# A change to a kernel

A Trainium2 kernel in raw Bass. Each change is traced through the code before it is run; then its result is given, and at the end why.

## The inputs

From the reference program:

~~~python
kernel_name = 'mk_vit_tower_cls_d1_tok_img1024_r4_2d10aa'
~~~

The reference program's inputs, by name, type and shape:

~~~text
x: float32 [8, 256, 64, 2]
cls_tok: float32 [1, 1, 256]
L0_tok_log_dt: float32 [256]
L0_tok_inv_A_real: float32 [256, 64]
L0_tok_A_imag: float32 [256, 64]
L0_tok_B_ri: float32 [256, 64, 2]
L0_attn_W_kqv: float32 [768, 256]
L0_attn_W_proj: float32 [256, 256]
L0_attn_q_norm_w: float32 [16]
L0_attn_k_norm_w: float32 [16]
L0_ffn_ln1_g: float32 [256]
L0_ffn_ln1_b: float32 [256]
L0_ffn_ln2_g: float32 [256]
L0_ffn_ln2_b: float32 [256]
L0_ffn_wq: float32 [256, 256]
L0_ffn_bq: float32 [256]
L0_ffn_wk: float32 [256, 256]
L0_ffn_bk: float32 [256]
L0_ffn_wv: float32 [256, 256]
L0_ffn_bv: float32 [256]
L0_ffn_wo: float32 [256, 256]
L0_ffn_bo: float32 [256]
L0_ffn_gate_w: float32 [256, 8]
L0_ffn_gate_b: float32 [8]
L0_ffn_w1: float32 [8, 256, 1024]
L0_ffn_b1: float32 [8, 1024]
L0_ffn_w2: float32 [8, 1024, 256]
L0_ffn_b2: float32 [8, 256]
~~~

## The kernel

This version passes the check below. Parts that the changes do not touch are left out, as marked.

~~~python
from contextlib import ExitStack
import numpy as np
import concourse.bass as bass
from concourse import mybir
F32 = mybir.dt.float32
BF16 = mybir.dt.bfloat16
I32 = mybir.dt.int32
U32 = mybir.dt.uint32
ALU = mybir.AluOpType
ACT = mybir.ActivationFunctionType
AX = mybir.AxisListType.X
P = 128
B = 8
SEQ = 256
T = SEQ + 1
C = 256
HEADS = 16
D = C // HEADS
NS = 64
KC = C // P
TILES = 2 + B * SEQ // P
PARTS = 6
KS = PARTS * D
GROUPS = HEADS // 4
E = 8
F = 1024
FC = F // P
SLOT_TILES = 24
SLOTS = SLOT_TILES * P
ROW = 2 * C + 1
NEG = -1.0e30
NO_ROW = 1 << 20
AB, AA = 64, 4
CH = 4
EXP_MIN, EXP_MAX = -87.3, 88.7
ROUND = 1.5 * 2.0 ** 23
LN2_HIGH = 355.0 / 512
LN2_LOW = float(np.log(2)) - LN2_HIGH
HC = 32
def constants():
# ... lines 41 to 52 left out
    own = np.zeros((P, HEADS, D))
    own[:HEADS] = (h[:, None] == h[None, :])[:, :, None]
    cols["own"] = own.reshape(P, -1)
    valid = np.ones((P, TILES))
# ... lines 57 to 59 left out
    cols["prefer"] = np.tile(E - np.arange(E), (P, TILES))
    cols["full"] = np.tile(P * np.arange(TILES - 1), (P, E))
    cols["tile_no"] = np.tile(np.repeat(np.arange(SLOT_TILES), E), (P, 1))
# ... lines 63 to 71 left out
    halfs["identb"] = np.eye(P)
    halfs["mask_q"] = np.where(p[None, :] > p[:, None], NEG, 0.0)
    halfs["mask_k"] = np.where(p[:, None] > p[None, :], NEG, 0.0)
    selc = np.zeros((P, HEADS))
    for part in range(3):
        selc[32 * part + h, h] = 1
    halfs["selc"] = selc
    halfs["sel"] = np.repeat(selc[:, :, None], P, 2).reshape(P, -1)
    atb, off = {}, 0
    for k, v in halfs.items():
# ... lines 82 to 90 left out
def after(eng, semaphore, value):
    if not (isinstance(value, int) and value <= 0):
        eng.wait_ge(semaphore, value)
def col(x, n=1):
    return slice(x, x + n) if isinstance(x, int) else bass.ds(x, n)
def over(ap, axis, n):
    v = ap.unsqueeze(axis)
    shape = list(v.shape)
    shape[axis] = n
    return v.broadcast_to(shape)
class Layer:
    def __init__(self, name, causal):
        self.name, self.causal = name, causal
        self.s_front, self.s_out = (1, 5) if causal else (7, 1)
        self.s_norm = 1 if causal else 4
        self.s_square, self.s_high = (6, 11) if causal else (20, 10)
def bass_vit_tower(nc, A, out, at, atb, n_table, n_tableb):
    ctx = ExitStack()
    with ctx:
        def sb(name, shape, dt=F32, where=None):
            return (where or ctx).enter_context(nc.sbuf_tensor(name, shape, dt))
        def sem(name):
            return ctx.enter_context(nc.semaphore(name))
        psT = ctx.enter_context(nc.psum_tensor("psT", [P, 4, 512], F32))
        bank4 = ctx.enter_context(nc.psum_tensor("bank4", [P, 512], F32))
        bank5 = ctx.enter_context(nc.psum_tensor("bank5", [P, 512], F32))
        bank6 = ctx.enter_context(nc.psum_tensor("bank6", [P, 512], F32))
        bank7 = ctx.enter_context(nc.psum_tensor("bank7", [P, 512], F32))
        x_seq = nc.dram_tensor("x_seq", [B, SEQ, C], F32, kind="Internal").ap()
        v_cls = [nc.dram_tensor(f"v_cls{n}", [B, C], F32, kind="Internal").ap() for n in range(2)]
        x_sorted = nc.dram_tensor("x_sorted", [SLOTS, ROW], F32, kind="Internal").ap()
# ... lines 122 to 132 left out
        def tab(name, parts=P):
            o, n = at[name]
            return table[0:parts, o:o + n]
# ... lines 136 to 155 left out
        def tabb(name, parts=P):
            o, n = atb[name]
            return tableb[0:parts, o:o + n]
# ... lines 159 to 162 left out
        QT = [sb(f"QT{n}", [KS, HEADS, T], BF16, att) for n in range(2)]
        KT = [sb(f"KT{n}", [KS, HEADS, T], BF16, att) for n in range(2)]
        QTc = sb("QTc", [KS, HEADS, B], BF16, att)
        KTc = sb("KTc", [KS, HEADS, B], BF16, att)
        QZ = sb("QZ", [KS, HEADS, 31], BF16, att)
        KZ = sb("KZ", [KS, HEADS, 31], BF16, att)
        VA = [sb(f"VA{n}", [P, 2, HEADS, 32], F32, att) for n in range(2)]
        VC = sb("VC", [HEADS, B, D], F32, att)
        VB = sb("VB", [P, HEADS, 32], F32, att)
        NM = sb("NM", [P, 2, HEADS], F32, att)
        NR = sb("NR", [P, 2, HEADS], F32, att)
        MS = sb("MS", [P, 2, 3, 32], BF16, att)
        NMC = sb("NMC", [HEADS, 1], F32, att)
        NRC = sb("NRC", [HEADS, 1], F32, att)
        MC = sb("MC", [HEADS, 1], BF16, att)
        M3 = [sb(f"M3{n}", [KS, T], BF16, att) for n in range(2)]
        EC = sb("EC", [P, T], F32, att)
# ... lines 180 to 189 left out
        vt = sb("vt", [P, 2, C], F32, att)
        qk = sb("qk", [P, 2, 2 * C], F32, att)
        ya = sb("ya", [P, 2, 2 * C], F32, att)
        yb = sb("yb", [P, 2, 2 * C], F32, att)
        ss = sb("ss", [P, 64], F32, att)
        msq = sb("msq", [P, 64], F32, att)
        root0 = sb("root0", [P, 64], F32, att)
        tmp = sb("tmp", [P, 64], F32, att)
        KSt = sb("KSt", [P, 2, HEADS, PARTS, D], BF16, att)
        QSt = sb("QSt", [P, 2, HEADS, PARTS, D], BF16, att)
        NPT = 8
        PT = [sb(f"PT{n}", [P, 2, T], F32, att) for n in range(NPT)]
        OT = sb("OT", [P, GROUPS, T], F32, att)
        OTc = sb("OTc", [P, GROUPS, B], F32, att)
        RZ = sb("RZ", [P, HEADS], F32, att)
        ON = sb("ON", [P, 2, C], F32, att)
        ONT = sb("ONT", [P, 4, P], F32, att)
# ... lines 207 to 212 left out
        GP = 3
# ... lines 214 to 230 left out
        XB = 4
# ... lines 232 to 244 left out
        cleared = sem("cleared"); z_done = sem("z_done"); zi_done = sem("zi_done")
        layers = []
        for name, causal in (("a", True), ("b", False)):
            L = Layer(name, causal)
            L.in_w = sem(name + "_in_w"); L.in_wo = sem(name + "_in_wo"); L.in_vec = sem(name + "_in_vec"); L.stat = sem(name + "_stat")
            L.mv = sem(name + "_mv"); L.rstd = sem(name + "_rstd"); L.hn = sem(name + "_hn")
            L.hnT_ps = sem(name + "_hnT_ps"); L.hnT = sem(name + "_hnT"); L.kq_ps = sem(name + "_kq_ps")
            L.qk = sem(name + "_qk"); L.v_ps = sem(name + "_v_ps"); L.v = sem(name + "_v"); L.va = sem(name + "_va")
            L.parts = sem(name + "_parts"); L.rest = sem(name + "_rest")
            L.kt_ps = sem(name + "_kt_ps"); L.qt_ps = sem(name + "_qt_ps"); L.kt = sem(name + "_kt")
# ... lines 255 to 264 left out
            if causal:
                L.rc = sem(name + "_rc"); L.turn = sem(name + "_turn"); L.root = sem(name + "_root")
            else:
                L.ck_ps = sem(name + "_ck_ps"); L.ck = sem(name + "_ck")
                L.stat_a = sem(name + "_stat_a"); L.mv_a = sem(name + "_mv_a"); L.rstd_a = sem(name + "_rstd_a")
                L.x2 = sem(name + "_x2"); L.hb = sem(name + "_hb")
            layers.append(L)
        r_stat = sem("r_stat"); r_mv = sem("r_mv"); r_rstd = sem("r_rstd")
        r_res = sem("r_res"); r_hn = sem("r_hn"); r_hb = sem("r_hb"); r_gn = sem("r_gn")
# ... lines 274 to 282 left out
        def settle(eng):
            eng.sem_inc(passed, 1)
        def store_rows(eng, n):
            eng.wait_ge(x_sb, 2 * CH - 1 + n)
            for j in range(4):
                for a in range(AA):
                    lane = 32 * j + B * a
                    eng.dma_start(
                        x_seq[:, n * P + 32 * j:n * P + 32 * (j + 1), a * AB:(a + 1) * AB],
                        xs_sb[lane:lane + B, n, :, :, :].rearrange("c q g b -> c (q g) b"),
                    ).then_inc(x_stored[n], 16)
        def load_rows(eng, n):
            eng.wait_ge(x_stored[n], 16 * 4 * AA)
            eng.dma_start(rows[:, 2:TILES, C:2 * C].rearrange("p (c j) f -> p c j f", j=2)[:, :, n, :],
                          x_seq[:, n * P:(n + 1) * P, :].rearrange("c p f -> p c f")).then_inc(x_loaded, 16)
        block = ctx.enter_context(nc.Block())
        @block.sync
        def _(sp):
# ... lines 301 to 304 left out
            for n in range(SLOT_TILES):
                sp.dma_start(x_sorted[n * P:(n + 1) * P, :], pad).then_inc(pad_stored, 16)
            sp.wait_ge(pad_stored, 16 * SLOT_TILES)
            sp.dma_start(rows_i[:, :, 2 * C:ROW], A["out_row"].unsqueeze(2), allow_slow_non_contiguous=True).then_inc(in_cls, 16)
            sp.dma_start(rows[0:B, 0, C:2 * C], A["cls"]).then_inc(in_cls, 16)
            sp.dma_start(lnv[:, :], A["lnv"]).then_inc(in_ln, 16)
            sp.dma_start(gate_in[:, :, :], A["gate_w"].rearrange("(k p) e -> p k e", p=P)).then_inc(in_ln, 16)
            for e in range(E):
                sp.dma_start(w1a[:, e, :], A["w1"][e, 0:P, :]).then_inc(in_w1, 16)
            sp.wait_ge(z_done, CH)
            sp.wait_ge(zi_done, CH)
            sp.dma_start(tableb[:, :], A["tableb"]).then_inc(in_tabb, 16)
            for n, L in enumerate(layers):
                if n:
                    sp.wait_ge(layers[0].v, B + 1)
                    sp.wait_ge(layers[0].turn, 14 * (B + 1))
                sp.dma_start(wqkv[:, :, :], A["wqkv"][n].rearrange("(k p) f -> p k f", p=P)).then_inc(L.in_w, 16)
                sp.dma_start(vecs[:, :], A["vecs"][n]).then_inc(L.in_vec, 16)
                if n:
                    sp.wait_ge(layers[0].h, B + 1)
                sp.dma_start(wout[:, :, :], A["wout"][n].rearrange("(k p) f -> p k f", p=P)).then_inc(L.in_wo, 16)
                if n == 0:
                    store_rows(sp, 0)
                    load_rows(sp, 0)
                sp.wait_ge(L.v, 1)
                sp.dma_start(v_cls[n].rearrange("b (h d) -> b h d", d=D), vt[0:B, 0, :].rearrange("p (h d) -> p h d", d=D)).then_inc(L.v_out, 16)
                sp.wait_ge(L.v_out, 16)
                sp.dma_start(VC[:, :, :], v_cls[n].rearrange("b (h d) -> h b d", d=D)).then_inc(L.vc, 16)
            L = layers[1]
            sp.wait_ge(L.h, B + 1)
            sp.wait_ge(L.otc, B)
# ... lines 336 to 348 left out
        def bank(n):
            return {4: bank4, 5: bank5, 6: bank6, 7: bank7}[n]
        def tile_x(c, j):
            return rows[:, col(2 * c + j), C:2 * C].rearrange("p o f -> p (o f)")
        def tile_n(c, j):
            return rows[:, col(2 * c + j), 0:C].rearrange("p o f -> p (o f)")
        def q_from(L, i):
            return 1 + i * P if L.causal else 0
        def score_ps(L, h, j):
            if L.causal:
                return bank(5 + h % 2)[:, j * (1 + P):j * (1 + P) + 1 + (j + 1) * P]
            return bank(5 + h % 2)[:, j * SEQ:(j + 1) * SEQ]
        def score_t_ps(L, h, i):
            if L.causal:
                return psT[:, h % 4, i * SEQ:i * SEQ + SEQ - i * P]
            return psT[:, 2 * (h % 2) + i, 0:T]
        def weights(L, h, i):
            if L.causal:
                return PT[h % NPT][:, :, :].rearrange("p i q -> p (i q)")[:, i * SEQ:i * SEQ + SEQ - i * P]
            return PT[h % NPT][:, i, 0:T]
        def expert_tiles(eng, one):
            for n in range(XB):
                one(eng, 0, n)
            with eng.Fori(1, SLOT_TILES // XB - 1) as m:
                for n in range(XB):
                    one(eng, m, n)
            for n in range(XB):
                one(eng, SLOT_TILES // XB - 1, n)
        def expert_of(eng, s):
            return eng.value_load(ex[0:1, col(s)], min_val=0, max_val=E - 1)
        def pe_turn_tokens(pe, L, c):
            pe.wait_ge(L.hn if L.causal else L.hb, 2 * c + 2)
            for j in range(2):
                for k in range(KC):
                    mm = pe.transpose(bank7[:, (2 * j + k) * P:(2 * j + k + 1) * P], hn[:, j, k * P:(k + 1) * P], ident)
            mm.then_inc(L.hnT_ps, 1)
        def pe_keys_queries(pe, L, c, j):
            if j == 0:
                pe.wait_ge(L.hnT, c + 1)
            else:
                pe.wait_ge(L.qk, 2 * c + 1)
            for k in range(KC):
                mm = pe.matmul(bank7[:, :], hnT[:, 2 * j + k, :], wqkv[:, k, 0:2 * C], start=(k == 0), stop=(k == KC - 1))
            mm.then_inc(L.kq_ps, 1)
        def pe_v(pe, L, c):
            for j in range(2):
                for k in range(KC):
                    mm = pe.matmul(bank7[:, j * C:(j + 1) * C], hnT[:, 2 * j + k, :], wqkv[:, k, 2 * C:3 * C],
                                   start=(k == 0), stop=(k == KC - 1), skip_group_check=True)
            mm.then_inc(L.v_ps, 1)
        def pe_stacks(pe, L, c, steps=range(4)):
# ... lines 400 to 428 left out
        def pe_class_scores(pe, L, c, buf):
            if not L.causal:
                for j in range(2):
                    for h in range(HEADS):
                        mm = pe.matmul(bank7[:, j * HEADS + h:j * HEADS + h + 1], QT[buf][:, h, 1 + j * P:1 + (j + 1) * P],
                                       KT[buf][:, h, 0:1], start=True, stop=True, skip_group_check=True)
                mm.then_inc(L.ck_ps, 1)
        def pe_class_queries(pe, L, c, buf):
            pe.wait_ge(L.mx, 32 * c)
            n = 1 if L.causal else T
            for h in range(HEADS):
                mm = pe.matmul(bank5[0:HEADS, 0:n], QZ[:, h, HEADS - 1 - h:2 * HEADS - 1 - h], KT[buf][:, h, 0:n],
                               start=(h == 0), stop=(h == HEADS - 1))
            mm.then_inc(L.scq_ps, 1)
        def pe_turn_maxima(pe, L, c):
            pe.wait_ge(L.ms, 4 * c)
            pv = bank6[:, :].bitcast(BF16)
            for j in range(2):
                mm = pe.transpose(pv[0:KS, j * P:(j + 1) * P], MS[:, j, :, :].rearrange("p a h -> p (a h)"), identb)
            mm.then_inc(L.m3_ps, 1)
        def pe_class_keys(pe, L, c, buf):
            pe.wait_ge(L.m3, c)
            pe.wait_ge(L.mc, 6 * c)
            pe.wait_ge(L.vb, 2 * c - 1)
            for h in range(HEADS):
                pe.matmul(bank7[0:HEADS, 0:T], KZ[:, h, HEADS - 1 - h:2 * HEADS - 1 - h], QT[buf][:, h, :],
                          start=(h == 0), stop=False)
            pe.matmul(bank7[0:HEADS, 0:T], tabb("selc", KS), M3[buf][:, :], start=False, stop=True).then_inc(L.sck_ps, 1)
# ... lines 457 to 486 left out
        def pe_turn_out(pe, L, c, j):
            if j == 0:
                pe.wait_ge(L.ot_raw, GROUPS * c)
            else:
                pe.wait_ge(L.on, 4 * (c - 1) + 2)
            for g in range(GROUPS):
                mm = pe.transpose(bank7[:, g * P:(g + 1) * P], OT[:, g, 1 + j * P:1 + (j + 1) * P], ident)
            mm.then_inc(L.to_ps, 1)
        def pe_turn_on(pe, L, c):
            pe.wait_ge(L.on, 4 * c)
            for j in range(2):
                for k in range(KC):
                    mm = pe.transpose(bank7[:, (2 * j + k) * P:(2 * j + k + 1) * P], ON[:, j, k * P:(k + 1) * P], ident)
            mm.then_inc(L.onT_ps, 1)
        def pe_project(pe, L, c):
            pe.wait_ge(L.onT, c)
            for j in range(2):
                for k in range(KC):
                    mm = pe.matmul(bank7[:, j * C:(j + 1) * C], ONT[:, 2 * j + k, :], wout[:, k, :],
                                   start=(k == 0), stop=(k == KC - 1), skip_group_check=True)
            mm.then_inc(L.pj_ps, 1)
        def pe_fronts(pe, L):
            pe_turn_tokens(pe, L, 0)
            pe_keys_queries(pe, L, 0, 0)
            pe_keys_queries(pe, L, 0, 1)
            pe.wait_ge(L.qk, 2)
            pe_v(pe, L, 0)
            pe.wait_ge(L.v, 1)
# ... lines 515 to 518 left out
            pe_keys_queries(pe, L, 1, 1)
            pe.wait_ge(L.qk, 4)
            pe_v(pe, L, 1)
            if L.causal:
                pe_stacks(pe, L, 0)
        def pe_round(pe, L, k, buf, value=True, score=True, front=True, back=True):
# ... lines 525 to 531 left out
            for h in range(HEADS):
# ... lines 533 to 551 left out
                if front and h == L.s_front + 3:
                    pe.wait_ge(L.qk, 2 * (k + 2) + 2)
                    pe_v(pe, L, k + 2)
                if back and h == L.s_out:
# ... lines 556 to 580 left out
        def score_heads(h):
            return range(max(h - 4, 0) * 8 // 5 if h < 14 else HEADS, min(max(h - 3, 0) * 8 // 5, HEADS))
        def rounds(eng, L, one):
            one(eng, L, 0, 0, value=False, back=False)
            one(eng, L, 1, 1, back=False)
            with eng.Fori(0, 2) as m:
                one(eng, L, 2 * m + 2, 0)
                one(eng, L, 2 * m + 3, 1)
            one(eng, L, 6, 0)
            one(eng, L, 7, 1, front=False)
            one(eng, L, 8, 0, front=False, score=False)
            one(eng, L, 9, 1, front=False, score=False, value=False)
# ... lines 593 to 634 left out
        def pe_sorted_turn(pe, m, n):
            pe.wait_ge(m_x[n], 16 * m + 16)
            for k in range(KC):
                mm = pe.transpose(bank(5 + n % 2)[:, k * P:(k + 1) * P], xst[n][:, k * P:(k + 1) * P], ident)
            mm.then_inc(m_xT_ps, 1)
        def pe_hidden(pe, s, n):
            pe.wait_ge(m_w, 2 * s + 2)
            pe.wait_ge(m_xT, s + 1)
            after(pe, m_midT, FC * (s - 1))
            for f in range(FC):
                for k in range(KC):
                    mm = pe.matmul(psT[:, 2 * (n % 2) + f // 4, (f % 4) * P:(f % 4 + 1) * P],
                                   w1s[n % 2][:, 2 * k + f // 4, (f % 4) * P:(f % 4 + 1) * P],
                                   xT[n % 2][:, k, :], start=(k == 0), stop=(k == KC - 1), skip_group_check=True)
                if f % 4 == 3:
                    mm.then_inc(m_midT_ps, 1)
        def pe_result(pe, s, n):
            e = expert_of(pe, s)
            after(pe, m_yb, s - 1)
            for k in range(FC):
                pe.wait_ge(m_midT, FC * s + k + 1)
                mm = pe.matmul(bank(4 + 3 * (n % 2))[:, 0:C], midT[n % 2][:, k // 4, k % 4, :],
                               w2[:, bass.ds(e, 1), k, :].rearrange("p o f -> p (o f)"),
                               start=(k == 0), stop=(k == FC - 1))
            mm.then_inc(m_y_ps, 1)
        def pe_expert_tile(pe, m, n):
            s = XB * m + n
            if not (isinstance(s, int) and s == SLOT_TILES - 1):
                pe_sorted_turn(pe, m + (n + 1) // XB, (n + 1) % XB)
            pe_hidden(pe, s, n)
            if not (isinstance(s, int) and s == 0):
                pe_result(pe, s - 1, (n - 1) % XB)
        def pe_experts(pe):
            pe.wait_ge(r_ex, 1)
            pe.wait_ge(r_slot, 1)
            pe.wait_ge(in_w1, 32 * E)
            pe.wait_ge(in_w2, 16 * E)
            pe_sorted_turn(pe, 0, 0)
            expert_tiles(pe, pe_expert_tile)
            pe_result(pe, SLOT_TILES - 1, XB - 1)
        def heads_of(y, kq):
            return y[:, :, kq * C:(kq + 1) * C].rearrange("p j (h d) -> p j h d", d=D)
        def act_tokens(act, L, c):
            act.wait_ge(L.hnT_ps, c + 1)
            act.activation(hnT[:, :, :].rearrange("p k q -> p (k q)"), bank7[:, :], ACT.Copy).then_inc(L.hnT, 1)
        def act_keys_queries(act, L, c, j):
            if L.causal:
                act.wait_ge(L.kq_ps, 2 * c + j + 1)
                if j == 0:
                    after(act, L.turn, 14 * c - 12)
                    after(act, L.rc, c)
                act.activation(qk[:, j, :], bank7[:, :], ACT.Copy).then_inc(L.qk, 1)
        def act_v(act, L, c):
            if L.causal:
                act.wait_ge(L.v_ps, c + 1)
                after(act, L.va, c)
                if isinstance(c, int) and c == 1:
                    act.wait_ge(L.v_out, 16)
                act.activation(vt[:, :, :].rearrange("p j f -> p (j f)"), bank7[:, :], ACT.Copy).then_inc(L.v, 1)
        def act_square(act, L, c):
            if L.causal:
                act.wait_ge(L.turn, 14 * c + 3)
                act.activation(yb[:, :, :], ya[:, :, :], ACT.Square).then_inc(L.root, 1)
        def act_root(act, L, c):
            if L.causal:
                act.wait_ge(L.turn, 14 * c + 5)
                act.activation(root0[:, :], msq[:, :], ACT.Ln).then_inc(L.root, 1)
                act.wait_ge(L.root, 3 * c + 2)
                act.activation(root0[:, :], root0[:, :], ACT.Exp, scale=-0.5).then_inc(L.root, 1)
        def act_high(act, L, c, kq):
            if kq == 0:
                act.wait_ge(L.turn if L.causal else L.qk, 14 * c + 14 if L.causal else 2 * c + 2)
                after(act, L.kt_ps, 4 * c)
                after(act, L.qt_ps, 4 * c)
                if L.causal and isinstance(c, int) and c == 0:
                    act.wait_ge(x_loaded, 32)
            st = (KSt, QSt)[kq]
            act.activation(st[:, :, :, 0, :], heads_of(ya if L.causal else qk, kq), ACT.Copy).then_inc(L.parts, 1)
        def act_mid(act, L, c, kq):
            st = (KSt, QSt)[kq]
            act.wait_ge(L.rest, 8 * c + kq + 1)
            act.activation(st[:, :, :, 3 if kq == 0 else 1, :], heads_of(yb, kq), ACT.Copy).then_inc(L.parts, 1)
        def act_stacks(act, L, c, buf, steps=range(4)):
            for s in steps:
                j, h0 = s // 2, 8 * (s % 2)
                act.wait_ge(L.kt_ps, 4 * c + s + 1)
                if s == 0:
                    after(act, L.st_ps, HEADS * (c - 2))
                    if isinstance(c, int) and c == 2:
                        act.wait_ge(L.cls, 2)
                act.activation(KT[buf][:, h0:h0 + 8, 1 + j * P:1 + (j + 1) * P],
                               bank5[:, :].bitcast(BF16)[0:KS, :].rearrange("p (h q) -> p h q", q=P),
                               ACT.Copy).then_inc(L.kt, 1)
        def act_maxima(act, L, c, buf):
            act.wait_ge(L.m3_ps, c)
            after(act, L.st_ps, HEADS * (c - 2))
            act.activation(M3[buf][:, 1:T], bank6[:, :].bitcast(BF16)[0:KS, 0:SEQ], ACT.Copy).then_inc(L.m3, 1)
        def act_exp(act, L, c, h):
            n = HEADS * (c - 1) + h
            act.wait_ge(L.st_ps, n + 1)
            after(act, L.pv, GROUPS * (c - 1) + h // 4 - NPT // 4 + 1)
            if L.causal:
                n_t = SEQ + P
                e = act.activation(PT[h % NPT][:, :, :].rearrange("p i q -> p (i q)")[:, 0:n_t], psT[:, h % 4, 0:n_t], ACT.Exp)
            else:
                e = act.activation(PT[h % NPT][:, :, :], psT[:, 2 * (h % 2):2 * (h % 2) + 2, 0:T], ACT.Exp)
            e.then_inc(L.exp, 1)
        def act_out(act, L, c, g):
            act.wait_ge(L.pv, GROUPS * (c - 1) + g + 1)
            after(act, L.to_ps, 2 * (c - 1))
            after(act, L.otc, c - 1)
            act.activation(OT[:, g, :], bank4[:, 0:T], ACT.Copy).then_inc(L.ot_raw, 1)
        def act_onT(act, L, c):
            act.wait_ge(L.onT_ps, c)
            act.activation(ONT[:, :, :].rearrange("p k q -> p (k q)"), bank7[:, :], ACT.Copy).then_inc(L.onT, 1)
# ... lines 750 to 771 left out
        def act_round(act, L, k, buf, value=True, score=True, front=True, back=True):
            if value:
                act.wait_ge(L.sck_ps, k)
                after(act, L.pv, GROUPS * (k - 1))
                act.activation(EC[0:HEADS, :], bank7[0:HEADS, 0:T], ACT.Exp).then_inc(L.ec, 1)
            for h in range(HEADS):
                if value:
# ... lines 779 to 804 left out
        def act_attention(act, L):
            act_fronts(act, L)
            rounds(act, L, act_round)
            act.wait_ge(L.onT_ps, B + 1)
            act.activation(ONT[:, 0:KC, 0:B], bank7[:, 0:KC * B].rearrange("p (k b) -> p k b", b=B), ACT.Copy).then_inc(L.onT, 1)
        def act_expert_tile(act, m, n):
            s = XB * m + n
            e = expert_of(act, s)
            after(act, m_midT_ps, 2 * (s - 1))
            for k, w in enumerate((w1a, w1b)):
                act.activation(w1s[n % 2][:, 2 * k:2 * k + 2, :],
                               w[:, bass.ds(e, 1), :].rearrange("p o (a f) -> p (o a) f", a=2), ACT.Copy).then_inc(m_w, 1)
            act.wait_ge(m_xT_ps, s + 1)
            act.activation(xT[n % 2][:, :, :].rearrange("p k q -> p (k q)"), bank(5 + n % 2)[:, 0:KC * P], ACT.Copy).then_inc(m_xT, 1)
        def tok_steps():
            yield "g0", 0, 0
            yield "g1", 0, 6
            yield "g2", 0, 7
            for k in range(6):
                yield "h", 1 << k, k
        def tok_operands(q, kind, width, k):
            def pick(ap):
                return ap.rearrange("p (j q g) -> p j q g", j=4, q=4)[:, :, q, :]
            G, H = (gre[q % 2], gim[q % 2]), (hre[q % 2], him[q % 2])
# ... lines 829 to 836 left out
                def rows_of(t, lo):
                    return t[:, :, :, :].rearrange("p (j g) a c -> p j g (a c)", j=4)[:, :, :, lo:lo + w]
# ... lines 839 to 843 left out
                def rows_of(t, lo):
                    return t[:, :, :].rearrange("p (j g) b -> p j g b", j=4)[:, :, :, lo:lo + w]
# ... lines 846 to 849 left out
        def dve_norm_stats(dve, c, x, stat, mv, s_stat, s_mv):
            settle(dve)
            for j in range(2):
                dve.bn_stats(stat[:, j, :], x(j)).then_inc(s_stat, 1)
            dve.wait_ge(s_stat, 2 * c + 2)
            settle(dve)
            for j in range(2):
                dve.bn_aggr(mv[:, j, :], stat[:, j, :]).then_inc(s_mv, 1)
        def dve_norm_out(dve, c, x, o, mv, rstd, s_rstd, s_out):
            dve.wait_ge(s_rstd, 2 * c + 2)
            for j in range(2):
                dve.tensor_scalar(o(j), x(j), mv[:, j, 0:1], rstd[:, j, :], ALU.subtract, ALU.mult).then_inc(s_out, 1)
        def dve_stats(dve, L, c):
            if L.causal:
                dve_norm_stats(dve, c, lambda j: tile_x(c, j), stat, mv, L.stat, L.mv)
            else:
                dve_norm_stats(dve, c, lambda j: tile_x(c, j), stat2, mv2, L.stat_a, L.mv_a)
        def dve_norm_ahead(dve, L, c, step):
            if not L.causal and step == 0:
                dve_norm_out(dve, c, lambda j: tile_x(c, j), lambda j: tile_n(c, j), mv2, rstd2, L.rstd_a, L.x2)
            if not L.causal and step == 1:
                dve.wait_ge(L.x2, 2 * c + 2)
                dve_norm_stats(dve, c, lambda j: tile_n(c, j), stat, mv, L.stat, L.mv)
        def dve_norm(dve, L, c):
            after(dve, L.hnT_ps, c)
            x = tile_x if L.causal else tile_n
            dve_norm_out(dve, c, lambda j: x(c, j), lambda j: hn[:, j, :], mv, rstd, L.rstd, L.hn)
        def dve_keys_queries(dve, L, c, j):
            if not L.causal:
                dve.wait_ge(L.kq_ps, 2 * c + j + 1)
                if j == 0:
                    after(dve, L.parts, 4 * c)
                    after(dve, L.rest, 8 * c)
                dve.tensor_tensor(qk[:, j, :], bank7[:, :], vecs[:, 0:2 * C], ALU.add).then_inc(L.qk, 1)
        def dve_v(dve, L, c):
            if not L.causal:
                dve.wait_ge(L.v_ps, c + 1)
                after(dve, L.va, c)
                if isinstance(c, int) and c == 1:
                    dve.wait_ge(L.v_out, 16)
                dve.tensor_tensor(vt[:, :, :], bank7[:, :].rearrange("p (j f) -> p j f", j=2),
                                  over(vecs[:, 2 * C:3 * C], 1, 2), ALU.add).then_inc(L.v, 1)
        def rope_table(name, c, d0, d1):
            first = 0 if isinstance(c, int) and c == 0 else 1
            t = tab(name).rearrange("p (k d) -> p k d", d=D)[:, first:first + 2, d0:d1]
            return over(t, 2, 2 * HEADS)
        def by_head(t):
            return t[:, :, :].rearrange("p j (h d) -> p j h d", d=D)
        def dve_turn(dve, L, c):
            if L.causal:
                dve.wait_ge(L.qk, 2 * c + 2)
                after(dve, L.rest, 8 * c)
                q, o, E2 = by_head(qk), by_head(yb), D // 2
                dve.tensor_tensor(o[:, :, :, 0:E2], q[:, :, :, E2:D], rope_table("sin", c, 0, E2), ALU.mult).then_inc(L.turn, 1)
                dve.tensor_tensor(o[:, :, :, E2:D], q[:, :, :, 0:E2], rope_table("sin", c, E2, D), ALU.mult).then_inc(L.turn, 1)
        def dve_squares(dve, L, c):
            if L.causal:
                dve.wait_ge(L.root, 3 * c + 1)
                dve.tensor_reduce(ss[:, :], yb[:, :, :].rearrange("p j (h d) -> p (j h) d", d=D), AX, ALU.add).then_inc(L.turn, 1)
                dve.wait_ge(L.turn, 14 * c + 4)
                dve.tensor_scalar(msq[:, :], ss[:, :], 1.0 / D, 1e-18, ALU.mult, ALU.max).then_inc(L.turn, 1)
        def dve_scale(dve, L, c):
            if L.causal:
                k = 14 * c
                dve.wait_ge(L.root, 3 * c + 3)
                dve.tensor_tensor(tmp[:, :], root0[:, :], root0[:, :], ALU.mult).then_inc(L.turn, 1)
                dve.wait_ge(L.turn, k + 6)
                dve.tensor_tensor(tmp[:, :], tmp[:, :], msq[:, :], ALU.mult).then_inc(L.turn, 1)
                dve.wait_ge(L.turn, k + 7)
                dve.tensor_scalar(tmp[:, :], tmp[:, :], -0.5, 1.5, ALU.mult, ALU.add).then_inc(L.turn, 1)
                dve.wait_ge(L.turn, k + 8)
                dve.tensor_tensor(tmp[:, :], tmp[:, :], root0[:, :], ALU.mult).then_inc(L.turn, 1)
                dve.wait_ge(L.turn, k + 9)
                dve.scalar_tensor_tensor(tmp[:, :], ss[:, :], 1.0 / D, tmp[:, :], ALU.mult, ALU.mult).then_inc(L.turn, 1)
                dve.wait_ge(L.turn, k + 10)
                dve.tensor_scalar(tmp[:, :], tmp[:, :], 1e-6, None, ALU.add).then_inc(L.turn, 1)
                dve.wait_ge(L.turn, k + 11)
                dve.reciprocal(ss[:, :], tmp[:, :]).then_inc(L.turn, 1)
                dve.wait_ge(L.turn, k + 12)
                dve.tensor_tensor(yb[:, :, :].rearrange("p j (h d) -> p (j h) d", d=D),
                                  ya[:, :, :].rearrange("p j (h d) -> p (j h) d", d=D),
                                  over(ss[:, :], 2, D), ALU.mult).then_inc(L.turn, 1)
        def dve_rest(dve, L, c, kq):
            y, st = ya if L.causal else qk, (KSt, QSt)[kq]
            dve.wait_ge(L.parts, 4 * c + kq + 1)
            if L.causal:
                dve.wait_ge(L.turn, 14 * c + 14)
            dve.tensor_tensor(heads_of(yb, kq), heads_of(y, kq), st[:, :, :, 0, :], ALU.subtract).then_inc(L.rest, 1)
        def dve_low(dve, L, c):
            k = 8 * c
            for kq, st in ((0, KSt), (1, QSt)):
                dve.wait_ge(L.parts, 4 * c + 2 + kq + 1)
                dve.wait_ge(L.rest, k + kq + 1)
                dve.tensor_tensor(st[:, :, :, 5 if kq == 0 else 2, :], heads_of(yb, kq),
                                  st[:, :, :, 3 if kq == 0 else 1, :], ALU.subtract).then_inc(L.rest, 1)
            dve.tensor_copy(KSt[:, :, :, 1:3, :].rearrange("p j h a d -> p (j h) a d"),
                            over(KSt[:, :, :, 0, :].rearrange("p j h d -> p (j h) d"), 2, 2)).then_inc(L.rest, 1)
            dve.tensor_copy(KSt[:, :, :, 4, :], KSt[:, :, :, 3, :]).then_inc(L.rest, 1)
            dve.tensor_copy(QSt[:, :, :, 3:5, :], QSt[:, :, :, 0:2, :]).then_inc(L.rest, 1)
            dve.tensor_copy(QSt[:, :, :, 5, :], QSt[:, :, :, 0, :]).then_inc(L.rest, 1)
        def dve_stacks(dve, L, c, buf, steps=range(4)):
            for s in steps:
                j, h0 = s // 2, 8 * (s % 2)
                dve.wait_ge(L.qt_ps, 4 * c + s + 1)
                if s == 0:
                    after(dve, L.st_ps, HEADS * (c - 2))
                    if isinstance(c, int) and c == 2:
                        dve.wait_ge(L.cls, 2)
                dve.tensor_copy(QT[buf][:, h0:h0 + 8, 1 + j * P:1 + (j + 1) * P],
                                bank6[:, :].bitcast(BF16)[0:KS, :].rearrange("p (h q) -> p h q", q=P)).then_inc(L.qt, 1)
        def dve_max(dve, L, c, h):
            dve.wait_ge(L.sq_ps, 32 * (c - 1) + 2 * h + 2)
            if L.causal:
                for j in range(2):
                    dve.tensor_reduce(NM[:, j, h:h + 1], score_ps(L, h, j), AX, ALU.max, negate=True).then_inc(L.mx, 1)
            else:
                dve.tensor_reduce(NM[:, :, h:h + 1], bank(5 + h % 2)[:, :].rearrange("p (j q) -> p j q", j=2),
                                  AX, ALU.max, negate=True).then_inc(L.mx, 2)
        def dve_maxima(dve, L, c):
            dve.wait_ge(L.mx, 32 * c)
# ... lines 970 to 983 left out
        def dve_class_maxima(dve, L, c, buf):
# ... lines 985 to 987 left out
            k = 6 * (c - 1)
            dve.tensor_reduce(NMC[:, :], bank5[0:HEADS, 0:n], AX, ALU.max, negate=True).then_inc(L.mc, 1)
            dve.wait_ge(L.mc, k + 1)
            dve.tensor_copy(M3[buf][0:HEADS, 0:1], NMC[:, :]).then_inc(L.mc, 1)
# ... lines 992 to 998 left out
        def dve_out(dve, L, c, j, parts=P):
            n = 4 * (c - 1) + 2 * j
            dve.wait_ge(L.to_ps, 2 * (c - 1) + j + 1)
            after(dve, L.on, n)
            after(dve, L.onT_ps, c - 1)
            v = bank7[0:parts, :].rearrange("p (h d) -> p h d", d=32)
            dve.reciprocal(RZ[0:parts, :], v[:, :, D]).then_inc(L.on, 1)
            dve.wait_ge(L.on, n + 1)
            dve.tensor_tensor(ON[0:parts, j, :].rearrange("p (h d) -> p h d", d=D), v[:, :, 0:D],
                              over(RZ[0:parts, :], 2, D), ALU.mult).then_inc(L.on, 1)
        def dve_add(dve, L, c):
            o = C if L.causal else 0
            dve.wait_ge(L.pj_ps, c)
            t = rows[:, col(2 * c, 2), o:o + C]
            dve.tensor_tensor(t, t, bank7[:, :].rearrange("p (j f) -> p j f", j=2), ALU.add).then_inc(L.h, 1)
        def dve_second(dve, L, n):
            if not L.causal:
                c = 0 if isinstance(n, int) and n == B else n + 1
                dve.wait_ge(r_res, 2 * n + 1)
                dve_norm_stats(dve, n, lambda j: tile_n(c, j), stat3, mv3, r_stat, r_mv)
        def dve_second_out(dve, L, n):
            if not L.causal:
                c = 0 if isinstance(n, int) and n == B else n + 1
                dve.wait_ge(r_res, 2 * n + 2)
                dve_norm_out(dve, n, lambda j: tile_n(c, j), lambda j: tile_n(c, j), mv3, rstd3, r_rstd, r_hn)
# ... lines 1024 to 1050 left out
        def dve_round(dve, L, k, buf, value=True, score=True, front=True, back=True):
# ... lines 1052 to 1089 left out
        def dve_attention(dve, L):
            dve.wait_ge(L.in_vec, 16)
            if not L.causal:
                dve.wait_ge(L.in_w, 16)
                dve.tensor_scalar(wqkv[:, :, C:2 * C], wqkv[:, :, C:2 * C], D ** -0.5, None, ALU.mult).then_inc(cleared, 1)
            dve.tensor_scalar(vecs[:, C:2 * C], vecs[:, C:2 * C], D ** -0.5, None, ALU.mult).then_inc(cleared, 1)
            dve.wait_ge(cleared, 13 if L.causal else 15)
            dve_fronts(dve, L)
# ... lines 1098 to 1105 left out
        def dve_routing(dve):
# ... lines 1107 to 1112 left out
            def step(ins):
                ins.then_inc(r_step, 1)
                n_r[0] += 1
                dve.wait_ge(r_step, n_r[0])
            dve.wait_ge(r_lg, TILES // 2)
            step(dve.tensor_reduce(lmax[:, :], lg[:, :, :], AX, ALU.max))
            step(dve.tensor_tensor(lc[:, :, :], lg[:, :, :], over(lmax[:, :], 2, E), ALU.is_equal))
            step(dve.tensor_tensor(lc[:, :, :], lc[:, :, :], tab("prefer").rearrange("p (t e) -> p t e", e=E), ALU.mult))
            step(dve.tensor_reduce(lmax[:, :], lc[:, :, :], AX, ALU.max))
            step(dve.tensor_scalar(lmax[:, :], lmax[:, :], 1.0, None, ALU.max))
            step(dve.tensor_tensor(oh[:, :, :], lc[:, :, :], over(lmax[:, :], 2, E), ALU.is_equal))
            step(dve.tensor_tensor(oh[:, :, :], oh[:, :, :], over(tab("valid"), 2, E), ALU.mult))
# ... lines 1125 to 1133 left out
            step(dve.tensor_tensor(base[:, :], ct[:, :], nt[:, :], ALU.subtract))
            step(dve.tensor_scalar(base[:, :], base[:, :], float(P), None, ALU.mult))
            step(dve.tensor_tensor(tot[:, :, :], cum[:, :, :], tot[:, :, :], ALU.subtract))
            step(dve.tensor_tensor(tot[:, :, :], tot[:, :, :], over(base[:, :], 2, TILES), ALU.add))
# ... lines 1138 to 1144 left out
            step(dve.tensor_reduce(exr[:, :], exf[:, :, :], AX, ALU.add))
            dve.tensor_scalar(ex[:, :], exr[:, :], float(E - 1), None, ALU.min).then_inc(r_ex, 1)
            dve.wait_ge(r_ex, 1)
        def dve_result(dve, s, n):
            e = expert_of(dve, s)
            dve.wait_ge(m_y_ps, s + 1)
            dve.tensor_tensor(yo[n], bank(4 + 3 * (n % 2))[:, 0:C], b2r[:, bass.ds(e, 1), :].rearrange("p o f -> p (o f)"),
                              ALU.add).then_inc(m_yb, 1)
            dve.wait_ge(m_yb, s + 1)
            dve.tensor_tensor(yo[n], yo[n], xst[n][:, C:2 * C], ALU.add).then_inc(m_yo, 1)
        def dve_expert_tile(dve, m, n):
            s = XB * m + n
            e = expert_of(dve, s)
            after(dve, m_y_ps, s - 1)
            for k in range(FC):
                if k % 4 == 0:
                    dve.wait_ge(m_midT_ps, 2 * s + k // 4 + 1)
                dve.tensor_scalar(midT[n % 2][:, k // 4, k % 4, :], psT[:, 2 * (n % 2) + k // 4, (k % 4) * P:(k % 4 + 1) * P],
                                  b1t[:, bass.ds(e, 1), k], 0.0, ALU.add, ALU.max).then_inc(m_midT, 1)
            if not (isinstance(s, int) and s == 0):
                dve_result(dve, s - 1, (n - 1) % XB)
        def dve_experts(dve):
            dve.wait_ge(in_moe, 32)
            expert_tiles(dve, dve_expert_tile)
            dve_result(dve, SLOT_TILES - 1, XB - 1)
        def root(pool, c, ve, mv, half, rstd, s_mv, s_rstd, eps):
            pool.wait_ge(s_mv, 2 * c + 2)
            settle(pool)
            pool.tensor_scalar(ve[:, :, :], mv[:, :, 1:2], eps, None, ALU.add).then_inc(s_rstd, 1)
            pool.wait_ge(s_rstd, 2 * c + 1)
            pool.tensor_tensor(rstd[:, :, :], ve[:, :, :], half.unsqueeze(2), ALU.pow).then_inc(s_rstd, 1)
        def pool_norm(pool, L, c):
            if not L.causal:
                root(pool, c, ve2, mv2, half[:, :], rstd2, L.mv_a, L.rstd_a, 1e-5)
            root(pool, c, ve, mv, half[:, :], rstd, L.mv, L.rstd, 1e-5)
            if not L.causal:
                pool.wait_ge(L.hn, 2 * c + 2)
                settle(pool)
                pool.tensor_tensor(hn[:, :, :], hn[:, :, :], over(vecs[:, 3 * C:4 * C], 1, 2), ALU.mult).then_inc(L.hb, 1)
                pool.wait_ge(L.hb, 2 * c + 1)
                settle(pool)
                pool.tensor_tensor(hn[:, :, :], hn[:, :, :], over(vecs[:, 4 * C:5 * C], 1, 2), ALU.add).then_inc(L.hb, 1)
        def pool_turn(pool, L, c):
            if L.causal:
                pool.wait_ge(L.qk, 2 * c + 2)
                after(pool, L.rest, 8 * c)
                after(pool, L.parts, 4 * c)
                pool.tensor_tensor(by_head(ya), by_head(qk), rope_table("cos", c, 0, D), ALU.mult).then_inc(L.rc, 1)
                pool.wait_ge(L.turn, 14 * c + 2)
                pool.wait_ge(L.rc, c + 1)
                settle(pool)
                pool.tensor_tensor(ya[:, :, :], ya[:, :, :], yb[:, :, :], ALU.add).then_inc(L.turn, 1)
        def pool_weights(pool, L, c):
            if L.causal:
                pool.wait_ge(L.turn, 14 * c + 13)
                settle(pool)
                pool.tensor_tensor(ya[:, :, :], yb[:, :, :], over(vecs[:, 0:2 * C], 1, 2), ALU.mult).then_inc(L.turn, 1)
        def pool_values(pool, L, c, buf):
            pool.wait_ge(L.v, c + 1)
            after(pool, L.pv, GROUPS * (c - 2))
            settle(pool)
            pool.tensor_copy(VA[buf][:, :, :, 0:D], by_head(vt)).then_inc(L.va, 1)
        def pool_column(pool, L, c, buf):
            after(pool, L.st_ps, HEADS * (c - 2))
            after(pool, L.scq_ps, c - 1)
            settle(pool)
            pool.tensor_copy(KT[buf][:, :, 0:1], KTc[:, :, col(c - 1)]).then_inc(L.col0, 1)
            pool.tensor_copy(QT[buf][:, :, 0:1], QTc[:, :, col(c - 1)]).then_inc(L.col0, 1)
            pool.tensor_copy(QZ[:, :, HEADS - 1:HEADS], QTc[:, :, col(c - 1)]).then_inc(L.col0, 1)
        def pool_second(pool, L, n):
            if not L.causal:
# ... lines 1216 to 1222 left out
                pool.tensor_tensor(x2, x2, n2, ALU.add).then_inc(r_res, 1)
                root(pool, n, ve3, mv3, half[:, :], rstd3, r_mv, r_rstd, 1e-5)
                pool.wait_ge(r_hn, 2 * n + 2)
                settle(pool)
# ... lines 1227 to 1230 left out
        def pool_class_key(pool, L, c):
            after(pool, L.sck_ps, c - 1)
            settle(pool)
            pool.tensor_copy(KZ[:, :, HEADS - 1:HEADS], KTc[:, :, col(c - 1)]).then_inc(L.vb, 1)
        def pool_class_value(pool, L, c):
            after(pool, L.pv, GROUPS * (c - 1))
            settle(pool)
            pool.tensor_tensor(VB[0:HEADS, :, 0:D], over(VC[:, col(c - 1), :].rearrange("p o d -> p (o d)"), 1, HEADS),
                               tab("own", HEADS).rearrange("p (h d) -> p h d", d=D), ALU.mult).then_inc(L.vb, 1)
        def pool_round(pool, L, k, buf, value=True, score=True, front=True, back=True):
# ... lines 1241 to 1280 left out
        def pool_scatter(pool):
# ... lines 1282 to 1285 left out
            for t in range(TILES):
                if t != 1:
                    n = B if t == 0 else P
                    pool.indirect_dma_start(out=x_sorted, out_offset=bass.IndirectOffsetOnAxis(ap=slot[0:n, t:t + 1], axis=0),
                                            in_=rows[0:n, t, :], in_offset=None).then_inc(sorted_out, 16)
            with pool.Fori(0, SLOT_TILES // XB) as m:
                for n in range(XB):
                    pool.wait_ge(m_yo, XB * m + n + 1)
                    settle(pool)
                    pool.indirect_dma_start(
                        out=out.rearrange("b t f -> (b t) f"),
                        out_offset=bass.IndirectOffsetOnAxis(ap=xst[n].bitcast(U32)[:, 2 * C:ROW], axis=0),
                        in_=yo[n], in_offset=None, bounds_check=B * T - 1, oob_is_err=False,
                    ).then_inc(m_out[n], 16)
            for n in range(XB):
                pool.wait_ge(m_out[n], 16 * (SLOT_TILES // XB))
        @block.tensor
        def _(pe):
            pe.wait_ge(in_tab, 16)
            for q in range(CH):
                pe.wait_ge(z_done, q + 1)
                pe.wait_ge(zi_done, q + 1)
                for n in range(2):
# ... lines 1309 to 1321 left out
                    mm.then_inc(x_ps, 1)
            for L in layers:
                pe_attention(pe, L)
            pe_routing(pe)
            pe_experts(pe)
        @block.scalar
        def _(act):
# ... lines 1329 to 1334 left out
            load_rows(act, 1)
            for L in layers:
                act_attention(act, L)
            act.wait_ge(r_hb, TILES)
# ... lines 1339 to 1349 left out
        def _(dve):
            dve.memset(rows[:, 0:2, 0:2 * C], 0.0).then_inc(filled, 1)
            n_z = [0]
            def z(ins):
                ins.then_inc(z_step, 1)
                n_z[0] += 1
                dve.wait_ge(z_step, n_z[0])
            dve.wait_ge(in_z, 32)
            ex_r, ex_n, ex_p = zt[:, 0:2, :], zt[:, 2:4, :], zt[:, 4:6, :]
            ex_i = zt[:, 6:8, :].bitcast(I32)
            z(dve.tensor_scalar(ex_r, zin[:, 0:2, :], EXP_MIN, EXP_MAX, ALU.max, ALU.min))
            z(dve.tensor_scalar(ex_n, ex_r, 1 / float(np.log(2)), ROUND, ALU.mult, ALU.add))
            z(dve.tensor_scalar(ex_n, ex_n, ROUND, None, ALU.subtract))
            z(dve.scalar_tensor_tensor(ex_r, ex_n, -LN2_HIGH, ex_r, ALU.mult, ALU.add))
            dve.tensor_scalar(ex_i, ex_n, 127.0, None, ALU.add).then_inc(z_step, 1)
            n_z[0] += 1
            z(dve.scalar_tensor_tensor(ex_r, ex_n, -LN2_LOW, ex_r, ALU.mult, ALU.add))
            z(dve.tensor_scalar(ex_p, ex_r, 1 / 5040, None, ALU.mult))
            for n in (720, 120, 24, 6, 2, 1):
                z(dve.scalar_tensor_tensor(ex_p, ex_p, 1 / n, ex_r, ALU.add, ALU.mult))
            z(dve.tensor_scalar(ex_i, ex_i, 23, None, ALU.logical_shift_left))
            z(dve.scalar_tensor_tensor(ex_r, ex_p, 1.0, zt[:, 6:8, :], ALU.add, ALU.mult))
            dt, ea = zt[:, 0, :], zt[:, 1, :]
# ... lines 1373 to 1383 left out
            z(dve.tensor_tensor(den, den, b, ALU.add))
            z(dve.reciprocal(den, den))
            z(dve.tensor_tensor(zr, num, den, ALU.mult))
            z(dve.scalar_tensor_tensor(zi, ui, 2.0, den, ALU.mult, ALU.mult))
            for k in range(8):
# ... lines 1389 to 1395 left out
                if k < 6:
                    z(dve.tensor_scalar(zn[:, k, :], zi, -1.0, None, ALU.mult))
            for n in range(2):
                dve.memset(hre[n][:, :, 0:1], 1.0).then_inc(h_one, 1)
            z(dve.tensor_scalar(zin[:, 3:5, :], zin[:, 3:5, :], 2.0, None, ALU.mult))
            n_d = 0
            for q in range(CH):
# ... lines 1403 to 1438 left out
            dve.wait_ge(in_cls, 32)
            for L in layers:
                dve_attention(dve, L)
            dve_routing(dve)
# ... lines 1443 to 1471 left out
def kernel(**inputs):
# ... lines 1473 to 1476 left out
    def by_state(x):
        return x.reshape(2, P, NS).transpose(0, 2, 1).reshape(P, P)
    def rep(x):
        return np.broadcast_to(x.reshape(1, -1), (P, x.size))
# ... lines 1481 to 1484 left out
    ker = dict(
# ... lines 1486 to 1491 left out
        vecs=np.stack([
            np.concatenate([rep(np.tile(a["L0_attn_k_norm_w"], HEADS)), rep(np.tile(a["L0_attn_q_norm_w"], HEADS)),
# ... lines 1494 to 1502 left out
    for k, v in ker.items():
        arrays["in_" + k] = np.ascontiguousarray(v)
        args[k] = nc.dram_tensor("in_" + k, v.shape, mybir.dt.from_np(v.dtype), kind="ExternalInput").ap()
    out = nc.dram_tensor("out", (B, T, C), F32, kind="ExternalOutput").ap()
# ... lines 1507 to 1510 left out
~~~

## The check

Each version is built for the chip and then run in the instruction-level simulator with its race detector on. The run must end, and the outputs must be finite and agree with the reference within bounds. A version can fail by a data race, a semaphore race, a deadlock, NaN or inf, wrong values, a read of memory that it has not written, or a refusal by the build. The simulator fills memory that was never written with NaN and refuses most reads of bytes that still belong to an earlier tile. The race detector takes semaphore waits and drains, with what follows from them, as order. Queue order serves between TensorE's matmuls and transposes, except in the row-tile case below; on another engine it does not order a compute instruction's write after an earlier compute instruction's read, whatever the distance. It also counts as data races, when nothing orders them, two engines on one PSUM bank and 32-partition quadrant, reads included; two matmuls from different row tiles of one tiling mode into one bank and quadrant; and two Pool instructions in which different Q7 cores both read or both write the same 16 partitions, the cores being counted from each operand's start partition. A wait on an engine's compute instruction covers its earlier compute instructions. Most reads of SBUF or PSUM bytes last written under another tensor's name are refused, padding included.

## Change 1, to the kernel above

~~~diff
--- before.py
+++ after.py
@@ -317,7 +317,7 @@
             for n, L in enumerate(layers):
                 if n:
                     sp.wait_ge(layers[0].v, B + 1)
-                    sp.wait_ge(layers[0].turn, 14 * (B + 1))
+                    sp.wait_ge(layers[0].turn, 13 * (B + 1))
                 sp.dma_start(wqkv[:, :, :], A["wqkv"][n].rearrange("(k p) f -> p k f", p=P)).then_inc(L.in_w, 16)
                 sp.dma_start(vecs[:, :], A["vecs"][n]).then_inc(L.in_vec, 16)
                 if n:
@@ -681,7 +681,7 @@
             if L.causal:
                 act.wait_ge(L.kq_ps, 2 * c + j + 1)
                 if j == 0:
-                    after(act, L.turn, 14 * c - 12)
+                    after(act, L.turn, 13 * c - 11)
                     after(act, L.rc, c)
                 act.activation(qk[:, j, :], bank7[:, :], ACT.Copy).then_inc(L.qk, 1)
         def act_v(act, L, c):
@@ -693,17 +693,15 @@
                 act.activation(vt[:, :, :].rearrange("p j f -> p (j f)"), bank7[:, :], ACT.Copy).then_inc(L.v, 1)
         def act_square(act, L, c):
             if L.causal:
-                act.wait_ge(L.turn, 14 * c + 3)
+                act.wait_ge(L.turn, 13 * c + 3)
                 act.activation(yb[:, :, :], ya[:, :, :], ACT.Square).then_inc(L.root, 1)
         def act_root(act, L, c):
             if L.causal:
-                act.wait_ge(L.turn, 14 * c + 5)
-                act.activation(root0[:, :], msq[:, :], ACT.Ln).then_inc(L.root, 1)
-                act.wait_ge(L.root, 3 * c + 2)
-                act.activation(root0[:, :], root0[:, :], ACT.Exp, scale=-0.5).then_inc(L.root, 1)
+                act.wait_ge(L.turn, 13 * c + 5)
+                act.activation(root0[:, :], msq[:, :], ACT.Sqrt).then_inc(L.root, 1)
         def act_high(act, L, c, kq):
             if kq == 0:
-                act.wait_ge(L.turn if L.causal else L.qk, 14 * c + 14 if L.causal else 2 * c + 2)
+                act.wait_ge(L.turn if L.causal else L.qk, 15 * c + 12 + kq if L.causal else 2 * c + 2)
                 after(act, L.kt_ps, 4 * c)
                 after(act, L.qt_ps, 4 * c)
                 if L.causal and isinstance(c, int) and c == 0:
@@ -904,28 +902,24 @@
                 dve.tensor_tensor(o[:, :, :, E2:D], q[:, :, :, 0:E2], rope_table("sin", c, E2, D), ALU.mult).then_inc(L.turn, 1)
         def dve_squares(dve, L, c):
             if L.causal:
-                dve.wait_ge(L.root, 3 * c + 1)
+                dve.wait_ge(L.root, 2 * c + 1)
                 dve.tensor_reduce(ss[:, :], yb[:, :, :].rearrange("p j (h d) -> p (j h) d", d=D), AX, ALU.add).then_inc(L.turn, 1)
-                dve.wait_ge(L.turn, 14 * c + 4)
-                dve.tensor_scalar(msq[:, :], ss[:, :], 1.0 / D, 1e-18, ALU.mult, ALU.max).then_inc(L.turn, 1)
+                dve.wait_ge(L.turn, 13 * c + 4)
+                dve.tensor_scalar(msq[:, :], ss[:, :], 1.0 / D, 1e-30, ALU.mult, ALU.max).then_inc(L.turn, 1)
         def dve_scale(dve, L, c):
             if L.causal:
-                k = 14 * c
-                dve.wait_ge(L.root, 3 * c + 3)
-                dve.tensor_tensor(tmp[:, :], root0[:, :], root0[:, :], ALU.mult).then_inc(L.turn, 1)
+                k = 13 * c
+                dve.wait_ge(L.root, 2 * c + 2)
+                dve.reciprocal(tmp[:, :], root0[:, :]).then_inc(L.turn, 1)
                 dve.wait_ge(L.turn, k + 6)
                 dve.tensor_tensor(tmp[:, :], tmp[:, :], msq[:, :], ALU.mult).then_inc(L.turn, 1)
                 dve.wait_ge(L.turn, k + 7)
-                dve.tensor_scalar(tmp[:, :], tmp[:, :], -0.5, 1.5, ALU.mult, ALU.add).then_inc(L.turn, 1)
+                dve.tensor_tensor(tmp[:, :], tmp[:, :], root0[:, :], ALU.add).then_inc(L.turn, 1)
                 dve.wait_ge(L.turn, k + 8)
-                dve.tensor_tensor(tmp[:, :], tmp[:, :], root0[:, :], ALU.mult).then_inc(L.turn, 1)
+                dve.tensor_scalar(tmp[:, :], tmp[:, :], 0.5, 1e-6, ALU.mult, ALU.add).then_inc(L.turn, 1)
                 dve.wait_ge(L.turn, k + 9)
-                dve.scalar_tensor_tensor(tmp[:, :], ss[:, :], 1.0 / D, tmp[:, :], ALU.mult, ALU.mult).then_inc(L.turn, 1)
+                dve.reciprocal(ss[:, :], tmp[:, :]).then_inc(L.turn, 1)
                 dve.wait_ge(L.turn, k + 10)
-                dve.tensor_scalar(tmp[:, :], tmp[:, :], 1e-6, None, ALU.add).then_inc(L.turn, 1)
-                dve.wait_ge(L.turn, k + 11)
-                dve.reciprocal(ss[:, :], tmp[:, :]).then_inc(L.turn, 1)
-                dve.wait_ge(L.turn, k + 12)
                 dve.tensor_tensor(yb[:, :, :].rearrange("p j (h d) -> p (j h) d", d=D),
                                   ya[:, :, :].rearrange("p j (h d) -> p (j h) d", d=D),
                                   over(ss[:, :], 2, D), ALU.mult).then_inc(L.turn, 1)
@@ -933,7 +927,7 @@
             y, st = ya if L.causal else qk, (KSt, QSt)[kq]
             dve.wait_ge(L.parts, 4 * c + kq + 1)
             if L.causal:
-                dve.wait_ge(L.turn, 14 * c + 14)
+                dve.wait_ge(L.turn, 15 * c + 12 + kq)
             dve.tensor_tensor(heads_of(yb, kq), heads_of(y, kq), st[:, :, :, 0, :], ALU.subtract).then_inc(L.rest, 1)
         def dve_low(dve, L, c):
             k = 8 * c
@@ -1190,13 +1184,13 @@
                 after(pool, L.rest, 8 * c)
                 after(pool, L.parts, 4 * c)
                 pool.tensor_tensor(by_head(ya), by_head(qk), rope_table("cos", c, 0, D), ALU.mult).then_inc(L.rc, 1)
-                pool.wait_ge(L.turn, 14 * c + 2)
+                pool.wait_ge(L.turn, 13 * c + 2)
                 pool.wait_ge(L.rc, c + 1)
                 settle(pool)
                 pool.tensor_tensor(ya[:, :, :], ya[:, :, :], yb[:, :, :], ALU.add).then_inc(L.turn, 1)
         def pool_weights(pool, L, c):
             if L.causal:
-                pool.wait_ge(L.turn, 14 * c + 13)
+                pool.wait_ge(L.turn, 12 * c + 11)
                 settle(pool)
                 pool.tensor_tensor(ya[:, :, :], yb[:, :, :], over(vecs[:, 0:2 * C], 1, 2), ALU.mult).then_inc(L.turn, 1)
         def pool_values(pool, L, c, buf):
~~~

### Trace

1. The diff, hunk by hunk.
 - `sp`: the wait on `layers[0].turn` goes from `14 * (B + 1)` to `13 * (B + 1)`.
 - `act_keys_queries`: the guard on writing `qk` becomes `13 * c - 11`.
 - `act_square`: the wait becomes `13 * c + 3`. `act_root`: the wait becomes `13 * c + 5`, and Ln plus Exp become one Sqrt from `msq` into `root0`.
 - `act_high`: the wait becomes `15 * c + 12 + kq`, inside `if kq == 0`.
 - `dve_squares`: the `root` wait becomes `2 * c + 1`, the `turn` wait `13 * c + 4`, and the floor 1e-30.
 - `dve_scale`: `k = 13 * c`, the `root` wait is `2 * c + 2`, and eight instructions become six on `tmp`, `root0`, `msq`, `ss`, `yb`.
 - `dve_rest`: the wait becomes `15 * c + 12 + kq`.
 - `pool_turn`: the wait becomes `13 * c + 2`. `pool_weights`: the wait becomes `12 * c + 11`.

2. First the increments of `L.turn` per value of c.
 - In the passing code: `dve_turn` gives 2, `pool_turn` 1 (the add into `ya`), `dve_squares` 2, `dve_scale` 8, `pool_weights` 1. That is 14, which agrees with the stride 14 and the final wait 14·9 = 126. The printed lines therefore hold every increment.
 - In the new code: `dve_turn` 1, 2; `pool_turn` 3; the reduce 4; the `msq` op 5; `reciprocal` 6; mult 7; add 8; `tensor_scalar` 9; `reciprocal` 10; the multiply into `yb` 11; `pool_weights` 12. That is 12 per c, and `pool_weights` still has one instruction with `.then_inc(L.turn, 1)`.
 - The waits use strides 13, 15 and 12 for a counter that climbs 12 per trip.

3. `L.root` per c: `act_square` gives one and the Sqrt gives one, 2 in all. `dve_squares` waits for `2 * c + 1` and `dve_scale` for `2 * c + 2`. At c = 0 these are 1 and 2, at c = 8 they are 17 and 18. These agree with the increments.

4. Trip c = 0 through the norm.
 - `dve_turn` brings turn to 2. `pool_turn` waits for 2 and adds, turn 3. `act_square` waits for 3 and writes `yb`, root 1. The reduce into `ss` follows, turn 4, then a wait for 4 and `msq`, turn 5.
 - `act_root` waits for 5 and writes `root0`, root 2.
 - `dve_scale`: wait root 2, `reciprocal(tmp, root0)` turn 6; wait 6, `tmp * msq` turn 7; wait 7, `+ root0` turn 8; wait 8, `tensor_scalar` turn 9; wait 9, `reciprocal(ss, tmp)` turn 10; wait 10, multiply into `yb` turn 11.
 - `pool_weights` waits for 12·0 + 11 = 11 and writes `ya`, turn 12. Each instruction of this chain on the engine waits until the one before it is complete, the first `reciprocal` through root 2, so the new chain is ordered.

5. Operands and values of the new chain. Sqrt reads and writes SBUF fp32 [P, 64]. The Trainium skill lists Sqrt as a ScalarE function with a loose budget. The expression 0.5·(msq / r + r) is one Newton step on that root, so the loose result is refined. The floor 1e-30 is positive and normal in fp32, its root is about 1e-15, and neither the reciprocal nor the sum overflows. Nothing here is refused or turns into inf.

6. `act_high` at c = 0: kq is 0 within that branch, so the wait is 12. `pool_weights` brings turn to 12, so it passes, and `parts` reaches 1 and then 2 as both kq run.

7. `dve_rest` at c = 0. The line is `dve.wait_ge(L.turn, 15 * c + 12 + kq)`. For kq = 0 the wait is 12, which is met. For kq = 1 the wait is 13, and trip 0 gives only 12. Question: can an increment of trip 1 supply the thirteenth, whatever the order in the partly hidden `dve_fronts`?
 - `dve_turn(1)` has `after(dve, L.rest, 8 * c)` ahead of its increments, a wait for `rest` 8. The `rest` increments per c are two from `dve_rest` and six from `dve_low` (two subtracts, four copies), so 8 needs the kq = 1 subtract of trip 0. This subtract is itself behind the wait for 13.
 - `pool_turn(1)` increments only after a wait for turn 13·1 + 2 = 15, and also waits for `rest` 8.
 - `dve_squares(1)` needs root 3 from `act_square(1)`, which waits for turn 16, and `dve_scale(1)` needs root 4 from the Sqrt in `act_root(1)`, which waits for turn 18. `pool_weights(1)` waits for 23.
 So no source of the thirteenth increment exists that does not need it first. The suspicion is not closed: DVE stands for ever at the kq = 1 subtract, or in another order at the `rest` wait of trip 1.

8. Three other stride mismatches, apart from this one. At trip 1, with turn at 12 + 2 = 14, `pool_turn` wants 15 and would hang by itself. `act_high(1)` wants 27 where trip 1 would end at 24. The `sp` wait for 13·9 = 117 exceeds the total 12·9 = 108, so layer b's `wqkv` would never be loaded. All three lie later than step 7 and point the same way.

9. Could a race show up before the hang? `act_keys_queries(1)` waits for 13 − 11 = 2, which is both of `dve_turn(0)`'s reads of `qk`, and `after(act, L.rc, c)` covers Pool's read. The old value 14 − 12 was also 2. In trip 0 `root0`, `msq`, `ss` and `tmp` are written for the first time and each reader waits on its writer, and each rewrite of `ss` and `tmp` waits for the instruction before it. In trip 0 the waits on `turn` up to 12 are met in one sequence, since DVE and Pool alternate behind waits, so no level is met by competing increments.

10. The order of the hidden `dve_fronts`, `act_fronts` and `pool_attention` does not matter to step 7, since the cycle uses only waits printed inside the helpers. Forecast: the build goes through, the front of layer a for tile 0 runs up to `rest` 1, and the simulator stops with `turn` at 12 and a wait for 13. This holds on every schedule; the hangs of step 8 rank after it.

Verdict before the run: it deadlocks (chance of passing: 2 in 100).

### Result

The version deadlocked.

~~~text
DeadlockException: Deadlock detected!
simulate(): machine quiescent with 48 timeline(s) still parked — deadlock:
  core 0 I-123: parked on SemWait { wait: SyncWait { sync_type: semaphore, id: 134, ant_name: Some("a_v"), wait_mode: sem_ge_imm, wait_value: Some(9), wait_reg: None }, receive_overhead_ns: 0 }
  core 0 I-13425: parked on SemWait { wait: SyncWait { sync_type: semaphore, id: 137, ant_name: Some("a_rest"), wait_mode: sem_ge_imm, wait_value: Some(8), wait_reg: None }, receive_overhead_ns: 8 }
  core 0 I-7348: parked on SemWait { wait: SyncWait { sync_type: semaphore, id: 137, ant_name: Some("a_rest"), wait_mode: sem_ge_imm, wait_value: Some(2), wait_reg: None }, receive_overhead_ns: 8 }
  core 0 I-772: parked on SemWait { wait: SyncWait { sync_type: semaphore, id: 137, ant_name: Some("a_rest"), wait_mode: sem_ge_imm, wait_value: Some(6), wait_reg: None }, receive_overhead_ns: 29 }
[cut]
~~~

## Trying a fix

Step 7 holds: the parked wait for a_rest 2 is that of act_mid(0, 1), kept from its count by the subtract that waits for turn 13; a_rest 8 follows. The message is cut before any turn line. Step 8's strides share the slip; all need 12.

~~~diff
--- before.py
+++ after.py
@@ -318,5 +318,5 @@
                 if n:
                     sp.wait_ge(layers[0].v, B + 1)
-                    sp.wait_ge(layers[0].turn, 13 * (B + 1))
+                    sp.wait_ge(layers[0].turn, 12 * (B + 1))
                 sp.dma_start(wqkv[:, :, :], A["wqkv"][n].rearrange("(k p) f -> p k f", p=P)).then_inc(L.in_w, 16)
                 sp.dma_start(vecs[:, :], A["vecs"][n]).then_inc(L.in_vec, 16)
@@ -682,5 +682,5 @@
                 act.wait_ge(L.kq_ps, 2 * c + j + 1)
                 if j == 0:
-                    after(act, L.turn, 13 * c - 11)
+                    after(act, L.turn, 12 * c - 10)
                     after(act, L.rc, c)
                 act.activation(qk[:, j, :], bank7[:, :], ACT.Copy).then_inc(L.qk, 1)
@@ -694,13 +694,13 @@
         def act_square(act, L, c):
             if L.causal:
-                act.wait_ge(L.turn, 13 * c + 3)
+                act.wait_ge(L.turn, 12 * c + 3)
                 act.activation(yb[:, :, :], ya[:, :, :], ACT.Square).then_inc(L.root, 1)
         def act_root(act, L, c):
             if L.causal:
-                act.wait_ge(L.turn, 13 * c + 5)
+                act.wait_ge(L.turn, 12 * c + 5)
                 act.activation(root0[:, :], msq[:, :], ACT.Sqrt).then_inc(L.root, 1)
         def act_high(act, L, c, kq):
             if kq == 0:
-                act.wait_ge(L.turn if L.causal else L.qk, 15 * c + 12 + kq if L.causal else 2 * c + 2)
+                act.wait_ge(L.turn if L.causal else L.qk, 12 * c + 12 if L.causal else 2 * c + 2)
                 after(act, L.kt_ps, 4 * c)
                 after(act, L.qt_ps, 4 * c)
@@ -905,9 +905,9 @@
                 dve.wait_ge(L.root, 2 * c + 1)
                 dve.tensor_reduce(ss[:, :], yb[:, :, :].rearrange("p j (h d) -> p (j h) d", d=D), AX, ALU.add).then_inc(L.turn, 1)
-                dve.wait_ge(L.turn, 13 * c + 4)
+                dve.wait_ge(L.turn, 12 * c + 4)
                 dve.tensor_scalar(msq[:, :], ss[:, :], 1.0 / D, 1e-30, ALU.mult, ALU.max).then_inc(L.turn, 1)
         def dve_scale(dve, L, c):
             if L.causal:
-                k = 13 * c
+                k = 12 * c
                 dve.wait_ge(L.root, 2 * c + 2)
                 dve.reciprocal(tmp[:, :], root0[:, :]).then_inc(L.turn, 1)
@@ -928,5 +928,5 @@
             dve.wait_ge(L.parts, 4 * c + kq + 1)
             if L.causal:
-                dve.wait_ge(L.turn, 15 * c + 12 + kq)
+                dve.wait_ge(L.turn, 12 * c + 12)
             dve.tensor_tensor(heads_of(yb, kq), heads_of(y, kq), st[:, :, :, 0, :], ALU.subtract).then_inc(L.rest, 1)
         def dve_low(dve, L, c):
@@ -1185,5 +1185,5 @@
                 after(pool, L.parts, 4 * c)
                 pool.tensor_tensor(by_head(ya), by_head(qk), rope_table("cos", c, 0, D), ALU.mult).then_inc(L.rc, 1)
-                pool.wait_ge(L.turn, 13 * c + 2)
+                pool.wait_ge(L.turn, 12 * c + 2)
                 pool.wait_ge(L.rc, c + 1)
                 settle(pool)
~~~

Every printed wait on turn now has the stride 12, with offsets 2, 3, 4, 5, 6 to 10, 11 and 12 that match the increments, and the final wait is 108. The qk guard 12 * c - 10 still names the second increment of the trip before. Left are an unprinted wait on turn or root with an old stride, and the values of Sqrt near the floor 1e-30; both seem unlikely. Chance of passing: 90 in 100.

The patched version passed the check.

The pass confirms that 12 counts per trip meet every wait on `turn`; the patched version was not run on a chip. The patch cures the fault and gives up no overlap or part of the change. No hunk was tested alone. "is that of act_mid(0, 1)" is only likely: its caller is left out, and the message names no helper.

## Why change 1 failed

By the code's own arithmetic, a wait above every reachable count never ends. Before the change, the stride 14 equalled the increments per trip and the offsets matched them, so each wait asked for a count that its producers gave without needing the waiter.

A chip would hang too, since the Trainium skill's page on debugging hangs names unsatisfiable semaphore waits as a cause; not run.

The trace in hindsight. Step 7 decided it, and steps 2 and 8 supplied the counts that a repair needs; all three recount. The further hangs named in step 8 are absent from the patched version, where `pool_turn`, `act_high` and the `sp` wait use stride 12. It keeps the Sqrt in `act_root` and the six instructions of `dve_scale`, so its pass agrees with steps 4 and 5. The order within the hidden `dve_fronts` stayed unseen, but step 7 did not rest on it.

To carry over. When a change adds or removes instructions that increment a semaphore, or edits a wait on it, recount the increments per trip and check the stride and offset of every wait on it, separately for each argument such as `kq`, from trip 0 on.
